# A change to a kernel

A Trainium2 kernel in raw Bass for eight cores. Each change is traced through the code before it is run; then its result is given, and at the end why.

## The inputs

From the reference program:

~~~python
kernel_name = 'mk_adaln_d1_jaxref_1024_f83685'
def setup_inputs(seed: int = 0):
    np.random.seed(seed)
    _w = jnp.asarray
    def _L0_attn_setup():
        import jax, jax.numpy as jnp
        import numpy as np
        B, S, D_IN = (4, 2048, 1024)
        D_Q = D_K = D_V = 1024
        key = jax.random.key(seed)
        ks = jax.random.split(key, 6)
        s = lambda d: 1.0 / np.sqrt(d)
        return {'x': jax.random.normal(ks[0], (B, S, D_IN), dtype=jnp.float32), 'Wk': jax.random.normal(ks[1], (D_K, D_IN), dtype=jnp.float32) * s(D_IN), 'Wq': jax.random.normal(ks[2], (D_Q, D_IN), dtype=jnp.float32) * s(D_IN), 'Wv': jax.random.normal(ks[3], (D_V, D_IN), dtype=jnp.float32) * s(D_IN), 'Wa': jax.random.normal(ks[4], (D_Q, D_K), dtype=jnp.float32) * s(D_K), 'Wb': jax.random.normal(ks[5], (D_V, D_V), dtype=jnp.float32) * s(D_V)}
    _L0_attn_in = _L0_attn_setup()
    def _L0_ffn_setup():
        import jax, jax.numpy as jnp
        import numpy as np
        BITS = 8
        LORA_RANK = 16
        LORA_ALPHA = 32
        SCALING = LORA_ALPHA / LORA_RANK
        def fake_quant_weight(w, bits=BITS):
            qmax = 2.0 ** (bits - 1) - 1
            scale = jnp.max(jnp.abs(w)) / qmax
            wq = jnp.clip(jnp.round(w / scale), -qmax - 1, qmax) * scale
            return w + jax.lax.stop_gradient(wq - w)
        def qat_lora_linear(x, W, b, A, B):
            Wq = fake_quant_weight(W)
            base = jnp.einsum('bsi,oi->bso', x, Wq) + b
            lora = jnp.einsum('bsr,or->bso', jnp.einsum('bsi,ri->bsr', x, A), B)
            return base + SCALING * lora
        key = jax.random.key(seed)
        ks = jax.random.split(key, 9)
        d, f = (1024, 4096)
        s_in = 1.0 / np.sqrt(d)
        s_ff = 1.0 / np.sqrt(f)
        return {'hidden_states': jax.random.normal(ks[0], (4, 2048, d), jnp.float32), 'W_fc': jax.random.normal(ks[1], (f, d), jnp.float32) * s_in, 'b_fc': jnp.zeros((f,), jnp.float32), 'A_fc': jax.random.normal(ks[2], (LORA_RANK, d), jnp.float32) * s_in, 'B_fc': jnp.zeros((f, LORA_RANK), jnp.float32), 'W_proj': jax.random.normal(ks[3], (d, f), jnp.float32) * s_ff, 'b_proj': jnp.zeros((d,), jnp.float32), 'A_proj': jax.random.normal(ks[4], (LORA_RANK, f), jnp.float32) * s_ff, 'B_proj': jnp.zeros((d, LORA_RANK), jnp.float32)}
    _L0_ffn_in = _L0_ffn_setup()
    _L0_c = _w((lambda *s: np.random.randn(*s).astype(np.float32) * 0.05)(4, 1024))
    _L0_wmod = _w((lambda *s: np.random.randn(*s).astype(np.float32) * 0.05)(1024, 6 * 1024) * (1024 ** -0.5))
    _d = {
        "L0_attn_x": _L0_attn_in["x"],
        "L0_attn_Wk": _L0_attn_in["Wk"],
        "L0_attn_Wq": _L0_attn_in["Wq"],
        "L0_attn_Wv": _L0_attn_in["Wv"],
        "L0_attn_Wa": _L0_attn_in["Wa"],
        "L0_attn_Wb": _L0_attn_in["Wb"],
        "L0_ffn_W_fc": _L0_ffn_in["W_fc"],
        "L0_ffn_b_fc": _L0_ffn_in["b_fc"],
        "L0_ffn_A_fc": _L0_ffn_in["A_fc"],
        "L0_ffn_B_fc": _L0_ffn_in["B_fc"],
        "L0_ffn_W_proj": _L0_ffn_in["W_proj"],
        "L0_ffn_b_proj": _L0_ffn_in["b_proj"],
        "L0_ffn_A_proj": _L0_ffn_in["A_proj"],
        "L0_ffn_B_proj": _L0_ffn_in["B_proj"],
        "L0_c": _L0_c,
        "L0_wmod": _L0_wmod,
    }
    _x0 = _d["L0_attn_x"]
    _d["L0_attn_x"] = jax.random.normal(jax.random.fold_in(jax.random.key(seed), 1), (4, 4096, 1024), dtype=_x0.dtype)
    del _x0
    return _d
~~~

## The kernel

This version passes the check below. Parts that the changes do not touch are left out, as marked.

~~~python
import numpy as np
import ml_dtypes
import concourse.bass as bass
import concourse.mybir as mybir
from concourse.bass_utils import run_bass_kernel_spmd
from concourse.alu_op_type import AluOpType as OP
from contextlib import ExitStack
F32 = mybir.dt.float32
BF16 = mybir.dt.bfloat16
AF = mybir.ActivationFunctionType
AX = mybir.AxisListType
S, OWN, D, FF, R = 4096, 2048, 1024, 4096, 16
NCH = 8
NQT = 16
NKT = 32
MAGIC = 12582912.0
SEG = ("sa", "ca", "ga", "sb", "cb", "gb")
SEG_COL = {"sa": 0, "ca": 1, "ga": 2, "sb": 3, "cb": 4, "gb": 5}
MACS = [8, 0, 8, 8, 8] + [0] * 11
AMAX_A = [0, 0, 3, 3, 3, 4, 4, 4, 4] + [0] * 7
AMAX_B = [0, 0, 2, 2, 2, 9, 8, 8, 8] + [0] * 7
QUANT_A = [0] * 10 + [2, 2, 2, 2, 2, 2]
QUANT_B = [0] * 9 + [6, 8, 8, 8, 8, 8, 6]
I_FIN = 9
NQO = 6
LOADS = []
FREED = []
SLOT = []
RING0 = (0, 1, 2, 3, 10, 11, 12, 13, 4, 5, 6, 7)
RING1 = (4, 5, 6, 7, 0, 1, 2, 3)
def _stage(kind, k, sem, count, slot):
    LOADS.append((kind, k))
    FREED.append((sem, count))
    SLOT.append(slot)
def _wm(k, slot):
    _stage("wm", k, "mac", k + 1, slot)
def _x(k, slot):
    _stage("x", k, "xnp" if k % 2 else "xn", k // 2 + 1, slot)
for _c in range(8):
    _stage("wa", _c, "wa", _c + 1, RING0[len(LOADS) % 12])
    _stage("wq", _c, "wq", _c + 1, RING0[len(LOADS) % 12])
for _c in range(8):
    _stage("wk", _c, "wk", _c + 1, RING0[len(LOADS) % 12])
for _k in range(4):
    _x(_k, RING0[len(LOADS) % 12])
for _k in range(16):
    _wm(_k, RING0[len(LOADS) % 12])
    if _k % 4 == 3:
        _x(4 + _k // 4, RING0[len(LOADS) % 12])
for _k in range(8, 32):
    _x(_k, RING1[len(LOADS) % 8])
N_X = len(LOADS)
for _k in range(8):
    _wm(16 + _k, len(LOADS) % 4)
for _c in range(8):
    _stage("wb", _c, "wb", _c + 1, len(LOADS) % 4)
for _c in range(8):
    _stage("wv", _c, "wv", _c + 1, len(LOADS) % 4)
N_START = len(LOADS)
RING = (0, 1, 2, 3, 8, 9)
_n = {"wm": 24, "am": 0, "qz": 0}
def _fill(kind, count):
    for _ in range(count):
        k = _n[kind]
        sem = {"wm": "mac", "am": "amx", "qz": "qz2"}[kind]
        _stage(kind, k, sem, k + 1, RING[(len(LOADS) - N_START) % 6])
        _n[kind] = k + 1
N_IT = []
for _i in range(NQT):
    _fill("am", AMAX_A[_i])
    _fill("qz", QUANT_A[_i])
    if _i == I_FIN:
        for _k in range(4):
            _stage("lo", _k, "lora", _k + 1, RING[(len(LOADS) - N_START) % 6])
    if _i >= 2:
        _fill("wm", MACS[_i])
    _fill("am", AMAX_B[_i])
    _fill("qz", QUANT_B[_i])
    N_IT.append(len(LOADS))
PLACE = {what: n for n, what in enumerate(LOADS)}
BEFORE, USES = [], []
for _m in range(len(LOADS)):
    _same = [j for j in range(_m) if SLOT[j] == SLOT[_m]]
    BEFORE.append(_same[-1] if _same else None)
    USES.append(len(_same) + 1)
SEMS = (
    "ld0", "kset", "silu", "st0", "st1", "st2", "st3", "st4", "st5", "st6", "st7", "st8", "st9", "st10", "st11", "st12", "st13",
    "wa", "wq", "wk", "wv", "wb", "mac", "mpe", "mev", "gbst",
    "t2mm", "t2a", "mmm", "ma", "vmm", "vev",
    "bns", "lnv", "lstd", "rstd", "nmean", "xn", "xnp", "xtr", "kfe", "hown", "qmm", "qev",
    "qb0", "qb1", "qb2", "qb3", "ql0", "ql1",
    "sA", "sB", "mA", "nm", "expA", "expB", "corr", "resc", "linv",
    "trA", "trB", "tAe", "tBe", "pv", "ahv", "aht", "ahe", "op", "x1v", "ln2",
    "xr", "x1s0", "x1s1", "x1s2", "x1s3",
    "gmx", "amx", "amr", "amst", "amg", "fin", "lora", "qz1", "qz2",
    "qf0", "qf1", "qf2", "qf3", "qf4", "qf5", "qp0", "qp1", "qp2", "qp3", "qp4", "qp5",
    "std2", "rs2", "wf0", "wf1", "wf2", "wf3", "wf4", "wf5", "wf6", "wf7",
    "wp0", "wp1", "wp2", "wp3", "gbl", "gbs", "fx0", "fx1", "fxn", "ftr", "fh2",
    "l1mm", "l1e", "fc", "gelu", "l2mm", "l2e", "pj", "pjm", "rl0", "rl1", "radd",
    "outv", "outd0", "outd1",
)
def build():
    nc = bass.Bass("TRN2", target_bir_lowering=False, dynamic_dma_scratch_size=4096)
    def dram(name, shape, dt, kind):
        return nc.dram_tensor(name, shape, dt, kind=kind).ap()
    def din(name, shape, dt=F32):
        return dram(name, shape, dt, "ExternalInput")
    x_in = din("x_in", [S, D])
    ccol_in = din("ccol_in", [128, 8])
    wmod_in = din("wmod_in", [D, 6 * D])
    wk_in = din("wk_in", [D, D])
    wq_in = din("wq_in", [D, D])
    wv_in = din("wv_in", [8, 128, 1024])
    wa_in = din("wa_in", [D, D])
    wbT_in = din("wbT_in", [D, D])
    wfcT_in = din("wfcT_in", [D, FF])
    wpjT_in = din("wpjT_in", [FF, D])
    bfc_in = din("bfc_in", [128, 32])
    bpj_in = din("bpj_in", [1, D])
    lora_in = din("lora_in", [4, 128, 1024])
    idb_in = din("idb_in", [128, 128], BF16)
    out_hbm = dram("out", [OWN, D], F32, "ExternalOutput")
    x1_hbm = dram("x1_sc", [OWN, D], F32, "Internal")
    q_hbm = dram("q_sc", [NQT, 128, NCH, 128], BF16, "Internal")
    wfq_hbm = dram("wfq_sc", [D, FF], BF16, "Internal")
    wpq_hbm = dram("wpq_sc", [FF, D], BF16, "Internal")
    gb_hbm = dram("gb_sc", [1, D], F32, "Internal")
    am_hbm = dram("am_sc", [128, 2], F32, "Internal")
    es = ExitStack()
    def sb(name, cols, dt=F32):
        return es.enter_context(nc.sbuf_tensor(name, [128, cols], dt))
    KF = sb("KF", 32768, BF16)
    VT = sb("VT", 32768, BF16)
    R2 = sb("R2", 8192, BF16)
    R1 = sb("R1", 8192, BF16)
    R3 = sb("R3", 8192, BF16)
    ST = sb("ST", 4096)
    XR = sb("XR", 1024)
    MA = sb("MA", 2048)
    BC = sb("BC", 2304)
    QS = sb("QS", 2048, BF16)
    idb = sb("idb", 128, BF16)
    ones = sb("ones", 128)
    epsc = sb("epsc", 1)
    ccol = sb("ccol", 8)
    scol = sb("scol", 8)
    bfc = sb("bfc", 32)
    cols = {n: sb(n + "_col", 8) for n in ("sa", "ca", "sb", "cb")}
    bst = sb("bst", 24)
    mv = sb("mv", 64)
    std1 = sb("std1", 32)
    rstd1 = sb("rstd1", 32)
    nmr1 = sb("nmr1", 32)
    mv2 = sb("mv2", 32)
    std2 = sb("std2", 16)
    rstd2 = sb("rstd2", 16)
    mcol = sb("mcol", 16)
    lcol = sb("lcol", 16)
    amt = sb("amt", 64)
    amr = sb("amr", 2)
    amg = sb("amg", 2)
    inv = sb("inv", 2)
    inv2 = sb("inv2", 2)
    qsc = sb("qsc", 2)
    def stg(n):
        t = SLOT[n]
        if t < 4:
            return ST[:, t * 1024:(t + 1) * 1024]
        if t < 8:
            return R2[:, (t - 4) * 2048:(t - 3) * 2048].bitcast(F32)
        if t < 10:
            return R3[:, (t - 8) * 2048:(t - 7) * 2048].bitcast(F32)
        return VT[:, 8192 + (t - 10) * 2048:8192 + (t - 9) * 2048].bitcast(F32)
    wa_sb, wq_sb = VT[:, 16384:24576], VT[:, 24576:32768]
    wk_sb, t2_sb = KF[:, 16384:24576], KF[:, 24576:32768]
    wb_sb, wv_sb = R3[:], R1[:]
    m_sb, wvb = R1[:], R1[:]
    alphaA, alphaB, alphaT = R2[:, 0:2048], R2[:, 2048:4096], R2[:, 4096:8192]
    acc = [MA[:, 0:1024], MA[:, 1024:2048]]
    ga_bc = BC[:, 0:1024]
    amb = BC[:, 0:256]
    ah = BC[:, 1024:1536].bitcast(BF16)
    ahT = BC[:, 1536:2048].bitcast(BF16)
    qout = [MA[:, 0:512].bitcast(BF16), MA[:, 512:1024].bitcast(BF16)] + [
        R3[:, 4096 + j * 1024:4096 + (j + 1) * 1024] for j in range(4)]
    afc = BC[:, 0:512].bitcast(BF16)
    bfcB = BC[:, 512:1024].bitcast(BF16)
    apj = BC[:, 2048:2304].bitcast(BF16)
    bpjB = MA[:, 1024:1536].bitcast(BF16)
    l1 = MA[:, 1536:1792].bitcast(BF16)
    l2 = MA[:, 1792:2048].bitcast(BF16)
    hid_tiles = [R2, R1]
    gbs_bc, gbb_bc = ST[:, 2048:3072], ST[:, 3072:4096]
    res = [MA[:, 0:1024], XR[:]]
    tmp = BC[:, 1024:1536]
    def hid(oc):
        return hid_tiles[oc // 16][:, (oc % 16) * 512:(oc % 16 + 1) * 512]
    def q_bank(n):
        return n % 4 if n < 24 else 4 + n % 2
    def tokens_after(n):
        if n < 8:
            return 8 + n // 2 if n % 2 == 1 else None
        return n + 4 if n < 24 else None
    def qring(n):
        t = n % 8
        if t < 4:
            return BC[:, 1024 + t * 256:1024 + (t + 1) * 256].bitcast(BF16)
        return XR[:, (t - 4) * 256:(t - 3) * 256].bitcast(BF16)
    def h2(tb):
        return R3[:, (tb % 2) * 4096:(tb % 2 + 1) * 4096]
    def kf(half, ic, t0, n):
        o = half * 16384 + ic * 2048 + t0
        return KF[:, o:o + n]
    def kf_tile(kt):
        half, t0 = kt // 16, (kt % 16) * 128
        return KF[:, half * 16384:(half + 1) * 16384].rearrange(
            "p (i t) -> p i t", i=8)[:, :, t0:t0 + 128]
    PS = es.enter_context(nc.psum_tensor("PS", [128, 4096], F32))
    def bank(b):
        return PS[:, b * 512:(b + 1) * 512]
    def bankT(b):
        return PS[:, b * 512:(b + 1) * 512].bitcast(BF16)
    pE = PS[:, 0:2048]
    pO = PS[:, 2048:3072]
    BO, BTA, BTB = 4, 6, 7
    COL_BANK = {0: 4, 1: 5, 3: 7, 4: 7}
    sm = {n: es.enter_context(nc.semaphore("s_" + n)) for n in SEMS}
    def st_wait(e, n):
        e.wait_ge(sm["st%d" % SLOT[n]], 16 * USES[n])
    def seg_src(k):
        seg, kc = SEG[k // 8], k % 8
        c0 = SEG_COL[seg] * 1024
        return wmod_in[kc * 128:(kc + 1) * 128, c0:c0 + 1024]
    def w_src(k):
        if k < 32:
            ic, fq = k // 4, k % 4
            return wfcT_in[ic * 128:(ic + 1) * 128, fq * 1024:(fq + 1) * 1024]
        return wpjT_in[(k - 32) * 128:(k - 31) * 128, :]
    def w_dst(k):
        if k < 32:
            ic, fq = k // 4, k % 4
            return wfq_hbm[ic * 128:(ic + 1) * 128, fq * 1024:(fq + 1) * 1024]
        return wpq_hbm[(k - 32) * 128:(k - 31) * 128, :]
    def src_of(kind, k):
        if kind == "wm":
            return seg_src(k)
        if kind == "x":
            return x_in[k * 128:(k + 1) * 128, :]
        if kind in ("am", "qz"):
            return w_src(k)
        if kind == "lo":
            return lora_in[k]
        if kind == "wv":
            return wv_in[k]
        w = {"wa": wa_in, "wq": wq_in, "wk": wk_in, "wb": wbT_in}[kind]
        return w[k * 128:(k + 1) * 128, :]
    def qstore_sem(k):
        return "q%s%d" % ("f" if k < 32 else "p", k % NQO)
    def qstore_count(k):
        return sum(1 for j in range(0 if k < 32 else 32, k + 1) if j % NQO == k % NQO)
    def all_stored(e, ks):
        for j in range(NQO):
            e.wait_ge(sm[qstore_sem(max(k for k in ks if k % NQO == j))],
                      16 * qstore_count(max(k for k in ks if k % NQO == j)))
    with nc.Block() as blk:
        @blk.sync
        def _(e):
            e.dma_start(out=ccol[:], in_=ccol_in).then_inc(sm["ld0"], 16)
            e.dma_start(out=idb[:], in_=idb_in).then_inc(sm["ld0"], 16)
            e.dma_start(out=bfc[:], in_=bfc_in).then_inc(sm["ld0"], 16)
            def load(n):
                if BEFORE[n] is not None:
                    e.wait_ge(sm[FREED[BEFORE[n]][0]], FREED[BEFORE[n]][1])
                if SLOT[n] in (8, 9) and BEFORE[n] is None:
                    e.wait_ge(sm["vmm"], 16)
                e.dma_start(out=stg(n), in_=src_of(*LOADS[n])
                            ).then_inc(sm["st%d" % SLOT[n]], 16)
            n_q = PLACE[("x", 20)]
            for n in range(n_q):
                load(n)
            e.wait_ge(sm["qb0"], 16 * 8)
            for i in range(2):
                e.dma_start(out=QS[:, i * 1024:(i + 1) * 1024], in_=q_hbm[i]
                            ).then_inc(sm["ql%d" % i], 16)
            for n in range(n_q, N_START):
                load(n)
            n = N_START
            for i in range(NQT):
                if i >= 1 and i + 1 < NQT:
                    e.wait_ge(sm["sB"], i)
                    if (i + 1) % 4 == 0:
                        e.wait_ge(sm["qb%d" % ((i + 1) // 4)], 16 * 8)
                    p = (i + 1) % 2
                    e.dma_start(out=QS[:, p * 1024:(p + 1) * 1024], in_=q_hbm[i + 1]
                                ).then_inc(sm["ql%d" % p], 16)
                while n < N_IT[i]:
                    load(n)
                    n += 1
            all_stored(e, range(32))
            e.wait_ge(sm["sB"], NQT)
            e.wait_ge(sm["hown"], 4)
            wf3 = wfq_hbm.rearrange("(i p) f -> p i f", p=128)
            kf3 = KF[:].rearrange("p (i f) -> p i f", i=8)
            def wf_load(j):
                e.dma_start(out=kf3[:, :, j * 512:(j + 1) * 512],
                            in_=wf3[:, :, j * 512:(j + 1) * 512]).then_inc(sm["wf%d" % j], 16)
            def fx_load(kt):
                if kt >= 2:
                    e.wait_ge(sm["fxn"], kt - 1)
                e.dma_start(out=ST[:, (kt % 2) * 1024:(kt % 2 + 1) * 1024],
                            in_=x1_hbm[kt * 128:(kt + 1) * 128, :]
                            ).then_inc(sm["fx%d" % (kt % 2)], 16)
            wf_load(0)
            e.wait_ge(sm["qz2"], 64)
            e.wait_ge(sm["x1s0"], 64)
            fx_load(0)
            fx_load(1)
            wf_load(1)
            e.wait_ge(sm["gbst"], 16)
            e.dma_start(out=gbs_bc, in_=gb_hbm.to_broadcast([128, D])
                        ).then_inc(sm["gbl"], 16)
            e.dma_start(out=gbb_bc, in_=bpj_in.to_broadcast([128, D])).then_inc(sm["gbl"], 16)
            wf_load(2)
            fx_load(2)
            wf_load(3)
            fx_load(3)
            for j in range(4, 8):
                wf_load(j)
            all_stored(e, range(32, 64))
            e.wait_ge(sm["pv"], NQT)
            wp3 = wpq_hbm.rearrange("(h p) o -> p h o", p=128)
            vt3 = VT[:].rearrange("p (h o) -> p h o", h=32)
            for j in range(4):
                e.dma_start(out=vt3[:, j * 8:(j + 1) * 8, :], in_=wp3[:, j * 8:(j + 1) * 8, :]
                            ).then_inc(sm["wp%d" % j], 16)
            for tb in range(4):
                for tt in range(4):
                    kt = tb * 4 + tt
                    s = kt % 2
                    if kt >= 2:
                        e.wait_ge(sm["outd%d" % s], 16 * (kt // 2))
                    if kt == 1:
                        e.wait_ge(sm["x1s3"], 64)
                        e.wait_ge(sm["ln2"], 16)
                    e.dma_start(out=res[s], in_=x1_hbm[kt * 128:(kt + 1) * 128, :]
                                ).then_inc(sm["rl%d" % s], 16)
                    if tb < 3:
                        if tt == 0:
                            e.wait_ge(sm["x1s%d" % (tb + 1)], 64)
                        fx_load(kt + 4)
        @blk.gpsimd
        def _(e):
            e.memset(ones[:], 1.0)
            e.memset(epsc[:], 1e-5).then_inc(sm["kset"], 1)
            def cast(kind, c, dst):
                n = PLACE[(kind, c)]
                st_wait(e, n)
                e.tensor_copy(out=dst[:, c * 1024:(c + 1) * 1024], in_=stg(n)
                              ).then_inc(sm[kind], 1)
            for c in range(8):
                cast("wq", c, wq_sb)
            for c in range(8):
                cast("wk", c, wk_sb)
            e.wait_ge(sm["qmm"], 32)
            for c in range(8):
                cast("wb", c, wb_sb)
            for c in range(8):
                cast("wv", c, wv_sb)
            def quant_store(k):
                e.wait_ge(sm["qz2"], k + 1)
                e.dma_start(out=w_dst(k), in_=qout[k % NQO]).then_inc(sm[qstore_sem(k)], 16)
            qk = 0
            for i in range(NQT + 2):
                t = i - 2
                if i == 5:
                    e.wait_ge(sm["mev"], 6)
                    e.dma_start(out=gb_hbm, in_=ga_bc[0:1, :]).then_inc(sm["gbst"], 16)
                if t >= 0:
                    if t == 0:
                        for b in range(4):
                            e.wait_ge(sm["qb%d" % b], 16 * 8)
                    else:
                        e.wait_ge(sm["x1s%d" % ((t - 1) // 4)], 16 * ((t - 1) % 4 + 1))
                        e.wait_ge(sm["ln2"], t)
                    e.dma_start(out=XR[:], in_=x_in[t * 128:(t + 1) * 128, :]
                                ).then_inc(sm["xr"], 16)
                if i == I_FIN:
                    e.wait_ge(sm["amr"], 2)
                    e.dma_start(out=am_hbm, in_=amr[:]).then_inc(sm["amst"], 16)
                    e.wait_ge(sm["amst"], 16)
                    e.wait_ge(sm["gbst"], 16)
                    e.dma_start(out=amb, in_=am_hbm.rearrange("p m -> (p m)")[None, :]
                                .to_broadcast([128, 256])).then_inc(sm["amg"], 16)
                if t >= 0:
                    e.wait_ge(sm["x1v"], 2 * (t + 1))
                    e.dma_start(out=x1_hbm[t * 128:(t + 1) * 128, :], in_=XR[:]
                                ).then_inc(sm["x1s%d" % (t // 4)], 16)
                if i < NQT:
                    for _j in range(QUANT_A[i] + QUANT_B[i]):
                        quant_store(qk)
                        qk += 1
            e.wait_ge(sm["gbs"], 2)
            for kt in range(16):
                s = kt % 2
                e.wait_ge(sm["rl%d" % s], 16 * (kt // 2 + 1))
                e.tensor_tensor(out=res[s], in0=res[s], in1=gbb_bc, op=OP.add
                                ).then_inc(sm["radd"], 1)
                if kt >= 1:
                    e.wait_ge(sm["outv"], 2 * kt)
                    e.dma_start(out=out_hbm[(kt - 1) * 128:kt * 128, :], in_=res[(kt - 1) % 2]
                                ).then_inc(sm["outd%d" % ((kt - 1) % 2)], 16)
            e.wait_ge(sm["outv"], 32)
            e.dma_start(out=out_hbm[15 * 128:16 * 128, :], in_=res[1]
                        ).then_inc(sm["outd1"], 16)
            e.wait_ge(sm["outd0"], 16 * 8)
            e.wait_ge(sm["outd1"], 16 * 8)
            e.engine_nop()
        @blk.vector
        def _(e):
            def mac(k):
                n = PLACE[("wm", k)]
                seg, kc = k // 8, k % 8
                st_wait(e, n)
                if kc == 0:
                    if seg >= 2:
                        e.wait_ge(sm["mpe"], seg - 1)
                    if k == 0:
                        e.wait_ge(sm["silu"], 1)
                    e.tensor_scalar(out=acc[seg % 2], in0=stg(n), scalar1=scol[:, 0:1],
                                    scalar2=None, op0=OP.mult).then_inc(sm["mac"], 1)
                else:
                    e.wait_ge(sm["mac"], k)
                    e.scalar_tensor_tensor(out=acc[seg % 2], in0=stg(n),
                                           scalar=scol[:, kc:kc + 1], in1=acc[seg % 2],
                                           op0=OP.mult, op1=OP.add).then_inc(sm["mac"], 1)
            def col_evict(seg):
                e.wait_ge(sm["mpe"], seg + 1)
                e.tensor_scalar(out=cols[SEG[seg]][:], in0=bank(COL_BANK[seg])[:, 0:8],
                                scalar1=1.0 if SEG[seg] in ("ca", "cb") else 0.0,
                                scalar2=None, op0=OP.add).then_inc(sm["mev"], 1)
            def gate_evict(seg, nself):
                e.wait_ge(sm["mpe"], seg + 1)
                e.tensor_copy(out=ga_bc, in_=pO).then_inc(sm["gmx"], 1)
                e.wait_ge(sm["gmx"], 3 * nself - 2)
                e.scalar_tensor_tensor(out=acc[seg % 2], in0=ga_bc, scalar=-1.0, in1=ga_bc,
                                       op0=OP.mult, op1=OP.max).then_inc(sm["gmx"], 1)
                e.tensor_scalar(out=ga_bc, in0=ga_bc, scalar1=0.0, scalar2=2.0, op0=OP.is_ge,
                                op1=OP.mult)
                e.wait_ge(sm["gmx"], 3 * nself - 1)
                e.tensor_scalar(out=acc[seg % 2], in0=acc[seg % 2], scalar1=0.25, scalar2=None, op0=OP.max
                                ).then_inc(sm["gmx"], 1)
                e.wait_ge(sm["gmx"], 3 * nself)
                e.scalar_tensor_tensor(out=ga_bc, in0=ga_bc, scalar=-1.0, in1=acc[seg % 2],
                                       op0=OP.add, op1=OP.mult).then_inc(sm["mev"], 1)
            def ln_stats(k):
                n = PLACE[("x", k)]
                st_wait(e, n)
                o = (k % 2) * 12
                e.bn_stats(out=bst[:, o:o + 6], in_=stg(n)[:, 0:512])
                e.bn_stats(out=bst[:, o + 6:o + 12], in_=stg(n)[:, 512:1024]
                           ).then_inc(sm["bns"], 1)
                e.wait_ge(sm["bns"], k + 1)
                e.bn_aggr(out=mv[:, 2 * k:2 * k + 2], in_=bst[:, o:o + 12]).then_inc(sm["lnv"], 1)
# ... lines 464 to 497 left out
                    ln_apply(k - 1)
            for j in range(16):
                mac(j)
                if j % 4 == 3:
                    k = 4 + j // 4
                    ln_stats(k)
                    ln_apply(k - 1)
                if j == 13:
                    col_evict(0)
            ln_apply(7)
            col_evict(1)
            own_block(0)
            for k in range(8, 32):
                ln_stats(k)
                if k > 8:
                    ln_apply(k - 1)
                if k in (9, 14, 21):
                    own_block({9: 1, 14: 2, 21: 3}[k])
            ln_apply(31)
            def amax(k):
                n = PLACE[("am", k)]
                st_wait(e, n)
                e.tensor_reduce(out=amt[:, k:k + 1], in_=stg(n), axis=AX.X, op=OP.max,
                                apply_absolute_value=True).then_inc(sm["amx"], 1)
            def quant1(k):
                n = PLACE[("qz", k)]
                st_wait(e, n)
                e.tensor_scalar(out=stg(n), in0=stg(n), scalar1=inv[:, k // 32:k // 32 + 1],
                                scalar2=MAGIC, op0=OP.mult, op1=OP.add).then_inc(sm["qz1"], 1)
            def scales():
                e.wait_ge(sm["amx"], 64)
                for m in range(2):
                    e.tensor_reduce(out=amr[:, m:m + 1], in_=amt[:, m * 32:(m + 1) * 32],
                                    axis=AX.X, op=OP.max).then_inc(sm["amr"], 1)
            def scales2():
                e.wait_ge(sm["amg"], 16)
                e.tensor_reduce(out=amg[:], in_=amb.rearrange("p (q m) -> p m q", m=2),
                                axis=AX.X, op=OP.max).then_inc(sm["fin"], 1)
                e.wait_ge(sm["fin"], 1)
                e.reciprocal(out=inv2[:], in_=amg[:]).then_inc(sm["fin"], 1)
                e.tensor_scalar(out=qsc[:], in0=amg[:], scalar1=1.0 / 127.0, scalar2=None,
                                op0=OP.mult).then_inc(sm["fin"], 1)
                e.wait_ge(sm["fin"], 2)
                e.tensor_scalar(out=inv[:], in0=inv2[:], scalar1=127.0, scalar2=None,
                                op0=OP.mult).then_inc(sm["fin"], 1)
                e.tensor_scalar(out=inv2[:], in0=inv2[:], scalar1=254.0, scalar2=None,
                                op0=OP.mult).then_inc(sm["fin"], 1)
                e.wait_ge(sm["fin"], 5)
            def lora_ops():
                e.memset(l1, 0.0)
                e.memset(l2, 0.0)
                for k, (dst, w, sc) in enumerate(((afc, 1024, None), (bfcB, 1024, inv2[:, 0:1]),
                                                  (apj, 512, None), (bpjB, 1024, inv2[:, 1:2]))):
                    n = PLACE[("lo", k)]
                    st_wait(e, n)
                    if sc is None:
                        e.tensor_copy(out=dst, in_=stg(n)[:, 0:w]).then_inc(sm["lora"], 1)
                    else:
                        e.tensor_scalar(out=dst, in0=stg(n)[:, 0:w], scalar1=sc, scalar2=None,
                                        op0=OP.mult).then_inc(sm["lora"], 1)
            def head_scale(t):
                e.wait_ge(sm["aht"], t + 1)
                for ic in range(8):
                    i_ = e.tensor_scalar(out=ahT[:, ic * 128:(ic + 1) * 128],
                                         in0=bankT(BTB)[:, ic * 128:(ic + 1) * 128],
                                         scalar1=cols["ca"][:, ic:ic + 1],
                                         scalar2=cols["sa"][:, ic:ic + 1],
                                         op0=OP.mult, op1=OP.add)
                i_.then_inc(sm["ahe"], 1)
            def residual(t):
                e.wait_ge(sm["xr"], 16 * (t + 1))
                for vc in range(2):
                    e.wait_ge(sm["op"], 2 * t + vc + 1)
                    e.tensor_tensor(out=XR[:, vc * 512:(vc + 1) * 512], in0=bank(BO + vc),
                                    in1=XR[:, vc * 512:(vc + 1) * 512], op=OP.add
                                    ).then_inc(sm["x1v"], 1)
                e.wait_ge(sm["x1v"], 2 * t + 2)
                e.bn_stats(out=bst[:, 0:6], in_=XR[:, 0:512])
                e.bn_stats(out=bst[:, 6:12], in_=XR[:, 512:1024]).then_inc(sm["bns"], 1)
                e.wait_ge(sm["bns"], 33 + t)
                e.bn_aggr(out=mv2[:, 2 * t:2 * t + 2], in_=bst[:, 0:12]).then_inc(sm["ln2"], 1)
            def sums(t):
                c, m = (t % 2) * 8, (t % 2) * 8
                e.wait_ge(sm["expB"], t + 1)
                e.scalar_tensor_tensor(out=lcol[:, c + 2:c + 3], in0=lcol[:, c:c + 1],
                                       scalar=mcol[:, m + 4:m + 5], in1=lcol[:, c + 1:c + 2],
                                       op0=OP.mult, op1=OP.add).then_inc(sm["linv"], 1)
                e.wait_ge(sm["linv"], 2 * t + 1)
                e.reciprocal(out=lcol[:, c + 3:c + 4], in_=lcol[:, c + 2:c + 3]
                             ).then_inc(sm["linv"], 1)
            def evict_a(i, g):
                e.wait_ge(sm["trA"], 2 * i + g + 1)
                e.tensor_copy(out=alphaT[:, g * 1024:(g + 1) * 1024], in_=bankT(BTA)
                              ).then_inc(sm["tAe"], 1)
            mk, ak, qk = 16, 0, 0
            for i in range(NQT):
                m = (i % 2) * 8
                if i >= 1:
                    sums(i - 1)
                if i == 5:
                    gate_evict(5, 2)
                if i >= 2:
                    head_scale(i - 2)
                for _j in range(AMAX_A[i]):
                    amax(ak)
                    ak += 1
                for _j in range(QUANT_A[i]):
                    quant1(qk)
                    qk += 1
                if i >= 2:
                    residual(i - 2)
                if i == 3 or i == 4:
                    col_evict(i)
                e.wait_ge(sm["sA"], i + 1)
                e.tensor_reduce(out=mcol[:, m:m + 1], in_=pE, axis=AX.X, op=OP.max, negate=True
                                ).then_inc(sm["mA"], 1)
                if i == 1:
                    gate_evict(2, 1)
                if i == I_FIN:
                    scales2()
                    lora_ops()
                for _j in range(MACS[i]):
                    mac(mk)
                    mk += 1
                for _j in range(AMAX_B[i]):
                    amax(ak)
                    ak += 1
                for _j in range(QUANT_B[i]):
                    quant1(qk)
                    qk += 1
                e.wait_ge(sm["sB"], i + 1)
                e.tensor_reduce(out=mcol[:, m + 2:m + 3], in_=pE, axis=AX.X, op=OP.max,
                                negate=True).then_inc(sm["nm"], 1)
                e.wait_ge(sm["nm"], 3 * i + 1)
                e.tensor_tensor(out=mcol[:, m + 1:m + 2], in0=mcol[:, m:m + 1],
                                in1=mcol[:, m + 2:m + 3], op=OP.min).then_inc(sm["nm"], 1)
                e.wait_ge(sm["nm"], 3 * i + 2)
                e.tensor_tensor(out=mcol[:, m + 3:m + 4], in0=mcol[:, m + 1:m + 2],
                                in1=mcol[:, m:m + 1], op=OP.subtract).then_inc(sm["nm"], 1)
                e.wait_ge(sm["corr"], i + 1)
                e.tensor_scalar(out=alphaA, in0=alphaA, scalar1=mcol[:, m + 4:m + 5],
                                scalar2=None, op0=OP.mult).then_inc(sm["resc"], 1)
                if i == 1:
                    for g in range(16):
                        e.wait_ge(sm["vmm"], (g // 2) * 2 + 2)
                        if g == 0:
                            e.wait_ge(sm["mev"], 3)
                        o = g * 512
                        e.tensor_tensor(out=wvb[:, o:o + 512],
                                        in0=bank((6, 7, 4, 5)[g % 4]),
                                        in1=ga_bc[:, (g % 2) * 512:(g % 2 + 1) * 512], op=OP.mult
                                        ).then_inc(sm["vev"], 1)
                evict_a(i, 0)
                evict_a(i, 1)
                if i == I_FIN - 1:
                    scales()
            sums(15)
            head_scale(14)
            residual(14)
            def ff_norm(kt):
                e.wait_ge(sm["fx%d" % (kt % 2)], 16 * (kt // 2 + 1))
                if kt >= 2:
                    e.wait_ge(sm["ftr"], kt - 1)
                e.tensor_scalar(out=QS[:, (kt % 2) * 1024:(kt % 2 + 1) * 1024],
                                in0=ST[:, (kt % 2) * 1024:(kt % 2 + 1) * 1024],
                                scalar1=mv2[:, 2 * kt:2 * kt + 1], scalar2=rstd2[:, kt:kt + 1],
                                op0=OP.subtract, op1=OP.mult).then_inc(sm["fxn"], 1)
            def ff_evict(kt):
                tb, tt = kt // 4, kt % 4
                e.wait_ge(sm["ftr"], kt + 1)
                if tb >= 2 and tt == 0:
                    e.wait_ge(sm["fc"], 32 * (tb - 1))
                for ic in range(8):
                    o = ic * 512 + tt * 128
                    i_ = e.tensor_scalar(out=h2(tb)[:, o:o + 128],
                                         in0=bankT(BTA + kt % 2)[:, ic * 128:(ic + 1) * 128],
                                         scalar1=cols["cb"][:, ic:ic + 1],
                                         scalar2=cols["sb"][:, ic:ic + 1],
                                         op0=OP.mult, op1=OP.add)
                i_.then_inc(sm["fh2"], 1)
            def ff_l1(tb):
                e.wait_ge(sm["l1mm"], tb + 1)
                e.tensor_copy(out=l1, in_=bank(BTA)).then_inc(sm["l1e"], 1)
            e.wait_ge(sm["qz2"], 64)
            all_stored(e, range(32, 64))
            e.wait_ge(sm["std2"], 1)
            e.reciprocal(out=rstd2[:, 0:14], in_=std2[:, 0:14]).then_inc(sm["rs2"], 1)
            e.wait_ge(sm["rs2"], 1)
            ff_norm(0)
            for kt in range(4):
                if kt + 1 < 4:
                    ff_norm(kt + 1)
                ff_evict(kt)
            ff_l1(0)
            head_scale(15)
            residual(15)
            e.wait_ge(sm["gbl"], 32)
            e.tensor_tensor(out=gbb_bc, in0=gbs_bc, in1=gbb_bc, op=OP.mult).then_inc(sm["gbs"], 1)
            e.wait_ge(sm["gbs"], 1)
            e.tensor_scalar(out=gbs_bc, in0=gbs_bc, scalar1=qsc[:, 1:2], scalar2=None,
                            op0=OP.mult).then_inc(sm["gbs"], 1)
            e.wait_ge(sm["std2"], 2)
            e.reciprocal(out=rstd2[:, 14:16], in_=std2[:, 14:16]).then_inc(sm["rs2"], 1)
            e.wait_ge(sm["rs2"], 2)
            e.wait_ge(sm["gbs"], 2)
            for tb in range(4):
                e.wait_ge(sm["l2mm"], 4 * (tb + 1))
                if tb > 0:
                    e.wait_ge(sm["pj"], 8 * tb)
                for j in range(4):
                    e.tensor_copy(out=l2[32 * j:32 * j + 16, :],
                                  in_=bank(0)[32 * j:32 * j + 16, :]).then_inc(sm["l2e"], 1)
                for tt in range(4):
                    kt = tb * 4 + tt
                    if tb < 3:
                        ff_norm(kt + 4)
                    for vc in range(2):
                        e.wait_ge(sm["pj"], 2 * kt + vc + 1)
                        if kt * 2 + vc > 0:
                            e.wait_ge(sm["outv"], 2 * kt + vc)
                        e.tensor_tensor(out=tmp, in0=bank(BO + vc),
                                        in1=gbs_bc[:, vc * 512:(vc + 1) * 512], op=OP.mult
                                        ).then_inc(sm["pjm"], 1)
                        e.wait_ge(sm["pjm"], 2 * kt + vc + 1)
                        e.wait_ge(sm["radd"], kt + 1)
                        e.tensor_tensor(out=res[kt % 2][:, vc * 512:(vc + 1) * 512], in0=tmp,
                                        in1=res[kt % 2][:, vc * 512:(vc + 1) * 512], op=OP.add
                                        ).then_inc(sm["outv"], 1)
                    if tb < 3:
                        ff_evict(kt + 4)
                if tb < 3:
                    ff_l1(tb + 1)
        @blk.scalar
        def _(e):
            e.wait_ge(sm["ld0"], 48)
            e.activation(out=scol[:], in_=ccol[:], func=AF.Silu).then_inc(sm["silu"], 1)
            def cast(kind, c, dst):
                n = PLACE[(kind, c)]
                st_wait(e, n)
                e.activation(out=dst[:, c * 1024:(c + 1) * 1024], in_=stg(n), func=AF.Copy
                             ).then_inc(sm[kind], 1)
            def std_dev(k):
                e.wait_ge(sm["lnv"], k + 1)
                e.activation(out=std1[:, k:k + 1], in_=mv[:, 2 * k + 1:2 * k + 2], func=AF.Sqrt,
                             bias=epsc[:, 0:1]).then_inc(sm["lstd"], 1)
            def keys(k):
                e.wait_ge(sm["xtr"], k + 1)
                if k == 16:
                    e.wait_ge(sm["mmm"], 16)
                e.activation(out=kf_tile(k),
                             in_=bankT(BTA + k % 2).rearrange("p (i t) -> p i t", i=8),
                             func=AF.Copy).then_inc(sm["kfe"], 1)
            def ln_apply(k):
                n = PLACE[("x", k)]
                st_wait(e, n)
                e.wait_ge(sm["nmean"], k // 2 + 1)
                if k == 17:
                    e.wait_ge(sm["t2mm"], 16)
                e.activation(out=VT[:, k * 1024:(k + 1) * 1024], in_=stg(n), func=AF.Identity,
                             scale=rstd1[:, k:k + 1], bias=nmr1[:, k:k + 1]
                             ).then_inc(sm["xnp"], 1)
            def queries(n):
                oc = n % 8
                e.wait_ge(sm["qmm"], n + 1)
                if n >= 8 and n % 8 == 0:
                    e.wait_ge(sm["qb%d" % (n // 8 - 1)], 16 * 8)
                e.activation(out=qring(n), in_=bank(q_bank(n)), func=AF.Copy,
                             scale=cols["ca"][:, oc:oc + 1]).then_inc(sm["qev"], 1)
            def query_store(n):
                b, oc = n // 8, n % 8
                e.wait_ge(sm["qev"], n + 1)
                e.dma_start(out=q_hbm[b * 4:(b + 1) * 4, :, oc, :].rearrange("a p q -> p a q"),
                            in_=qring(n).rearrange("p (a q) -> p a q", a=4)
                            ).then_inc(sm["qb%d" % b], 16)
            def fold1(g):
                e.wait_ge(sm["t2mm"], g + 1)
                e.activation(out=t2_sb[:, g * 512:(g + 1) * 512], in_=bank(g % 8), func=AF.Copy
                             ).then_inc(sm["t2a"], 1)
            def fold2(g):
                e.wait_ge(sm["mmm"], g + 1)
                e.activation(out=m_sb[:, g * 512:(g + 1) * 512], in_=bank(g % 6), func=AF.Copy
                             ).then_inc(sm["ma"], 1)
# ... lines 780 to 807 left out
            def next_tokens(k):
                if k + 3 < 32:
                    std_dev(k + 3)
                if k + 2 < 32 and k % 2 == 1:
                    ln_apply(k + 2)
                keys(k)
# ... lines 814 to 823 left out
            def evict_b(i, g):
                e.wait_ge(sm["trB"], 2 * i + g + 1)
                o = 2048 + g * 1024
                e.activation(out=alphaT[:, o:o + 1024], in_=bankT(BTA), func=AF.Copy
                             ).then_inc(sm["tBe"], 1)
            def quant2(k):
                e.wait_ge(sm["qz1"], k + 1)
                if k >= NQO:
                    e.wait_ge(sm[qstore_sem(k - NQO)], 16 * qstore_count(k - NQO))
                if k == 0:
                    e.wait_ge(sm["mev"], 6)
                e.activation(out=qout[k % NQO], in_=stg(PLACE[("qz", k)]), func=AF.Copy,
                             bias=-MAGIC).then_inc(sm["qz2"], 1)
            def heads(i):
                c = (i % 2) * 8
                e.wait_ge(sm["pv"], i + 1)
                e.wait_ge(sm["linv"], 2 * i + 2)
                if i >= 1:
                    e.wait_ge(sm["aht"], i)
                e.activation(out=ah, in_=pO, func=AF.Copy, scale=lcol[:, c + 3:c + 4]
                             ).then_inc(sm["ahv"], 1)
            qk = 0
            for i in range(NQT):
                m, c = (i % 2) * 8, (i % 2) * 8
                if i >= 1:
# ... lines 849 to 915 left out
        def _(e):
            def mm(out, lhsT, rhs, k, n):
                return e.matmul(out=out, lhsT=lhsT, rhs=rhs, start=(k == 0), stop=(k == n - 1))
            def t2(g, c):
                kc, h = g // 2, g % 2
                return mm(bank(g % 8), wa_sb[:, c * 1024 + kc * 128:c * 1024 + (kc + 1) * 128],
                          wq_sb[:, c * 1024 + h * 512:c * 1024 + (h + 1) * 512], c, 8)
# ... lines 923 to 934 left out
            def tokens(k):
                e.wait_ge(sm["xnp" if k % 2 else "xn"], k // 2 + 1)
                if k == 0:
                    e.wait_ge(sm["ld0"], 48)
                if k >= 2:
                    e.wait_ge(sm["kfe"], k - 1)
                for ic in range(8):
                    i_ = e.transpose(out=bankT(BTA + k % 2)[:, ic * 128:(ic + 1) * 128],
                                     in_=VT[:, k * 1024 + ic * 128:k * 1024 + (ic + 1) * 128],
                                     identity=idb[:])
                i_.then_inc(sm["xtr"], 1)
# ... lines 946 to 958 left out
            def mod_cols(seg):
                e.wait_ge(sm["mac"], 8 * (seg + 1))
                for ic in range(8):
                    i_ = e.matmul(out=bank(COL_BANK[seg])[:, ic:ic + 1],
                                  lhsT=acc[seg % 2][:, ic * 128:(ic + 1) * 128],
                                  rhs=ones[:, 0:1], start=True, stop=True)
                i_.then_inc(sm["mpe"], 1)
            def mod_gate(seg):
                e.wait_ge(sm["mac"], 8 * (seg + 1))
                for h in range(2):
                    i_ = e.matmul(out=bank(BO + h), lhsT=ones[:],
                                  rhs=acc[seg % 2][:, h * 512:(h + 1) * 512],
                                  start=True, stop=True)
                i_.then_inc(sm["mpe"], 1)
            def vfold(ic):
                for h in range(2):
                    b_ = (6, 7, 4, 5)[(2 * ic + h) % 4]
                    for c in range(8):
                        i_ = mm(bank(b_),
                                wv_sb[:, ic * 1024 + c * 128:ic * 1024 + (c + 1) * 128],
                                wb_sb[:, c * 1024 + h * 512:c * 1024 + (h + 1) * 512], c, 8)
                    i_.then_inc(sm["vmm"], 1)
# ... lines 981 to 1007 left out
            def scores(i, half, part):
                p = i % 2
                for oc in (2 * part, 2 * part + 1):
                    for jb in range(4):
                        i_ = mm(bank(jb), QS[:, p * 1024 + oc * 128:p * 1024 + (oc + 1) * 128],
                                kf(half, oc, jb * 512, 512), oc, 8)
                if part == 3:
                    i_.then_inc(sm["sB" if half else "sA"], 1)
            def flip(alpha, g, sem):
                for j in range(8):
                    jb = g * 8 + j
                    i_ = e.transpose(out=bankT(BTA)[:, j * 128:(j + 1) * 128],
                                     in_=alpha[:, jb * 128:(jb + 1) * 128], identity=idb[:])
                i_.then_inc(sm[sem], 1)
            def values(i, j0, j1):
                for jc in range(j0, j1):
                    for vc in range(2):
                        i_ = mm(bank(BO + vc), alphaT[:, jc * 128:(jc + 1) * 128],
                                VT[:, jc * 1024 + vc * 512:jc * 1024 + (vc + 1) * 512], jc, 32)
                if j1 == 32:
                    i_.then_inc(sm["pv"], 1)
            def heads_t(t):
                e.wait_ge(sm["ahv"], t + 1)
                for ic in range(8):
                    i_ = e.transpose(out=bankT(BTB)[:, ic * 128:(ic + 1) * 128],
                                     in_=ah[:, ic * 128:(ic + 1) * 128], identity=idb[:])
                i_.then_inc(sm["aht"], 1)
            def out_proj(t):
                e.wait_ge(sm["ahe"], t + 1)
                for vc in range(2):
                    for ic in range(8):
                        i_ = mm(bank(BO + vc), ahT[:, ic * 128:(ic + 1) * 128],
                                wvb[:, ic * 1024 + vc * 512:ic * 1024 + (vc + 1) * 512], ic, 8)
                    i_.then_inc(sm["op"], 1)
            e.wait_ge(sm["qev"], 24)
            e.wait_ge(sm["kfe"], 16)
            for i in range(NQT):
                e.wait_ge(sm["ql%d" % (i % 2)], 16 * (i // 2 + 1))
                if i == 5:
# ... lines 1047 to 1117 left out
            def ff_tokens(kt):
                e.wait_ge(sm["fxn"], kt + 1)
                if kt >= 2:
                    e.wait_ge(sm["fh2"], kt - 1)
                for ic in range(8):
                    i_ = e.transpose(out=bankT(BTA + kt % 2)[:, ic * 128:(ic + 1) * 128],
                                     in_=QS[:, (kt % 2) * 1024 + ic * 128:
                                            (kt % 2) * 1024 + (ic + 1) * 128], identity=idb[:])
                i_.then_inc(sm["ftr"], 1)
            def ff_l1(tb):
                e.wait_ge(sm["fh2"], 4 * (tb + 1))
                if tb == 0:
                    e.wait_ge(sm["lora"], 4)
                for ic in range(8):
                    i_ = mm(bank(BTA), afc[:, ic * 128:(ic + 1) * 128],
                            h2(tb)[:, ic * 512:(ic + 1) * 512], ic, 8)
                i_.then_inc(sm["l1mm"], 1)
# ... lines 1135 to 1210 left out
_NC_CACHE = {}
def _get_nc():
    if "nc" not in _NC_CACHE:
        _NC_CACHE["nc"] = build()
    return _NC_CACHE["nc"]
def kernel(L0_attn_x, L0_attn_Wk, L0_attn_Wq, L0_attn_Wv, L0_attn_Wa, L0_attn_Wb,
           L0_ffn_W_fc, L0_ffn_b_fc, L0_ffn_A_fc, L0_ffn_B_fc, L0_ffn_W_proj,
           L0_ffn_b_proj, L0_ffn_A_proj, L0_ffn_B_proj, L0_c, L0_wmod):
    def f32(a):
        return np.ascontiguousarray(np.asarray(a, dtype=np.float32))
# ... lines 1221 to 1223 left out
    a_pj, b_pjB = f32(L0_ffn_A_proj), f32(L0_ffn_B_proj)
    lora = np.zeros((4, 128, 1024), np.float32)
    for j in range(4):
        for ic in range(8):
            lora[0, :, ic * 128 + 32 * j:ic * 128 + 32 * j + R] = \
                a_fc[:, ic * 128:(ic + 1) * 128].T
        for g in range(8):
            oc = 4 * g + j
            lora[1, 32 * j:32 * j + R, g * 128:(g + 1) * 128] = \
                b_fcB[oc * 128:(oc + 1) * 128, :].T
    for hc in range(32):
        lora[2, :, hc * 16:(hc + 1) * 16] = a_pj[:, hc * 128:(hc + 1) * 128].T
    for j in range(4):
        lora[3, 32 * j:32 * j + R, :] = b_pjB.T
    common = {
        "wmod_in": f32(L0_wmod),
# ... lines 1240 to 1248 left out
        "bpj_in": f32(np.asarray(L0_ffn_b_proj).reshape(1, D)),
        "lora_in": lora,
        "idb_in": np.eye(128, dtype=ml_dtypes.bfloat16),
    }
# ... lines 1253 to 1269 left out
~~~

## The check

Each version is built for the chip and then run in the instruction-level simulator with its race detector on. The run must end, and the outputs must be finite and agree with the reference within bounds. A version can fail by a data race, a semaphore race, a deadlock, NaN or inf, wrong values, a read of memory that it has not written, or a refusal by the build. The simulator fills memory that was never written with NaN and refuses most reads of bytes that still belong to an earlier tile.

## Change 1, to the kernel above

~~~diff
--- before.py
+++ after.py
@@ -69,13 +69,13 @@
 for _i in range(NQT):
     _fill("am", AMAX_A[_i])
     _fill("qz", QUANT_A[_i])
-    if _i == I_FIN:
-        for _k in range(4):
-            _stage("lo", _k, "lora", _k + 1, RING[(len(LOADS) - N_START) % 6])
     if _i >= 2:
         _fill("wm", MACS[_i])
     _fill("am", AMAX_B[_i])
     _fill("qz", QUANT_B[_i])
+    if _i == NQT - 1:
+        for _k in range(4):
+            _stage("lo", _k, "lora", _k + 1, RING[(len(LOADS) - N_START) % 6])
     N_IT.append(len(LOADS))
 PLACE = {what: n for n, what in enumerate(LOADS)}
 BEFORE, USES = [], []
@@ -615,7 +615,6 @@
                     gate_evict(2, 1)
                 if i == I_FIN:
                     scales2()
-                    lora_ops()
                 for _j in range(MACS[i]):
                     mac(mk)
                     mk += 1
@@ -651,6 +650,7 @@
                 evict_a(i, 1)
                 if i == I_FIN - 1:
                     scales()
+            lora_ops()
             sums(15)
             head_scale(14)
             residual(14)
~~~

### Trace

1. The hunks.
   - Hunk 1 moves staging of `lo` 0..3 from i = 9 to the end of i = 15. It touches `LOADS`, `SLOT`, `FREED`, `PLACE`, `N_IT` and the ring slots (ST, R3).
   - Hunk 2 removes `lora_ops()` from vector iteration 9.
   - Hunk 3 calls it after the vector loop, before `sums(15)`. It writes l1, l2, afc, bfcB, apj, bpjB (BC, MA), reads four stage slots and increments `lora`.

2. Slots of the moved loads. The ring is `RING = (0, 1, 2, 3, 8, 9)`, indexed by `(len(LOADS) - N_START) % 6`.
   - am: AMAX_A sums to 25 and AMAX_B to 39, together 64.
   - wm for i >= 2: 8+8+8 = 24.
   - qz: QUANT_A sums to 12 and QUANT_B to 6+40+6 = 52, together 64.
   - So 152 loads precede `lo` 0, and 152 % 6 = 2. `lo` 0 takes slot 2, `lo` 1 slot 3, `lo` 2 slot 8, `lo` 3 slot 9.
   - The two loads before them, offsets 150 and 151, are qz 62 and 63 in slots 0 and 1.

3. Do the four loads wait correctly for their slots? The earlier users of slots 2, 3, 8, 9 are offsets 146..149, which are qz 58..61. `load` waits for `qz2` at 59, 60, 61, 62. Those quant2 instructions need only earlier qz loads, so no cycle arises. `USES` is recomputed by the table, so `st_wait` in `lora_ops` asks for the right count. This part closes.

4. Do the new write times of the destinations collide?
   - afc and bfcB lie in BC[0:1024], shared with ga_bc and amb. The gate folding is at i = 1 and i = 5, its store is waited for through `gbst` before amb is loaded, and amb is read in `scales2` at i = 9 on the same engine.
   - apj is BC[2048:2304], beyond ahT, which ends at 2048.
   - bpjB, l1 and l2 are MA[1024:2048], which is acc[1]. Its last user is gate 5, at i = 5; `qout` uses only MA[0:1024].
   - inv2 is final after `e.wait_ge(sm["fin"], 5)`.
   - PE's first use waits at `e.wait_ge(sm["lora"], 4)` in `ff_l1(0)`, which vector reaches without needing that matmul.

   No fault is found among the destinations.

5. What next writes slots 8 and 9? They are R3[0:4096], which is h2(0). Its writer is vector's `ff_evict(0..3)`, later in the same stream than the `lora_ops` reads, and qout[2..5] start at R3 column 4096. That ordering is on one engine's queue, which the Trainium skill describes as strict FIFO for VectorE, and several semaphore waits on later work lie between.

6. What next writes slots 2 and 3? They are ST[:, 2048:3072] and ST[:, 3072:4096], exactly `gbs_bc, gbb_bc`. Sync fills them with `e.dma_start(out=gbs_bc, in_=gb_hbm.to_broadcast([128, D])` and then the gbb_bc load. Is either ordered after vector's reads of `lo` 0 and `lo` 1? Sync's waits before it, after issuing the `lo` loads, are:
   - `all_stored(e, range(32))`
   - `sB` >= 16
   - `hown` >= 4
   - `qz2` >= 64
   - `x1s0` >= 64
   - `gbst` >= 16

   None is `lora`, and none is `st2` or `st3`. Before the change, `qz2` >= 64 covered every last occupant of ST; now slots 2 and 3 are last occupied by `lo`, freed by `lora`.

7. Could one of those waits imply `lora` indirectly? `quant1(63)` on vector is in QUANT_B of iteration 15, before `e.wait_ge(sm["sB"], i + 1)`. Scalar's `quant2(63)` needs `qz1` >= 64 and the store of qz 57. The scalar loop's placement of it is left out. `sB` = 16 comes from PE's second-half scores, before vector's nm, corr, resc and both `evict_a(15, ·)`, and `lora_ops` comes only after those. `x1s0` concerns tokens 0..3 and `gbst` is from i = 5. No printed line makes any of these depend on `lora_ops`.

8. The two writers of slot 2 also clash. The `lo` 0 DMA and the gbs_bc DMA are both issued from sync, with no wait on `st2` between them. The Trainium skill (DMA) states that two DMAs through the same engine are not ordered, and only the completion semaphore orders them. So write against write is unordered for ST[2048:3072], and likewise for `lo` 1 against gbb_bc.

9. Remaining effects. fx_load(0) and fx_load(1) write slots 0 and 1, whose last occupants qz 62 and 63 are covered by `qz2` >= 64. A bad interleaving would put gate or bias rows into afc and bfcB, giving wrong values. That outcome depends on timing, while the missing order is there on any schedule.

10. Weighing. The certain fault is the unordered overlap in ST[2048:4096]: DMA writes of gbs_bc and gbb_bc against vector's reads of `lo` 0 and 1, and against the `lo` DMA writes themselves. Deadlock and build refusal have no support. Forecast: the race detector should report a data race on ST.

Verdict before the run: it fails with a data race (chance of passing: 4 in 100).

### Result

The version failed with a data race.

~~~text
RaceCondition: Single-core race (core 0)
WRITE(ST) without proper synchronization with prior op WRITE(ST) that updates s_st2 to 624, but this WRITE only waited on s_st2 >= 608. Both are SDMA packets (numbered per (queue, engine) ring, over the whole run, in the order their producers registered them): prior is packets on HWDGE queue of SP (qSPDynamicHW) engines 0,1,2,3,4,5,6,7,8,9,10,11,12,13,14,15 (#267 on engine 0); current is packets on HWDGE queue of SP (qSPDynamicHW) engines 0,1,2,3,4,5,6,7,8,9,10,11,12,13,14,15 (#275 on engine 0): same ring (engine 0), but no packet from #267 up to (not including) #275 carries DMB or WB, and a b [cut]
Prior Instruction I-568 :  SP DMACopy out=[dt.float32@ST_set+2048:[[4096, 128], [1, 1024]]] in=[dt.float32@lora_in_set:[[1024, 128], [1, 1024]]] queue=qSPDynamicHW mode=Copy oob_is_err=True cce_op=AluOpType.bypass single_packet=False ant_dge_precooked=True  update:S[s_st2]+=16
Current Instruction I-590 :  SP DMACopy out=[dt.float32@ST_set+2048:[[4096, 128], [1, 1024]]] in=[dt.float32@gb_sc_set:[[0, 128], [1, 1024]]] queue=qSPDynamicHW mode=Copy oob_is_err=True cce_op=AluOpType.bypass single_packet=False ant_dge_precooked=True  update:S[s_gbl]+=16
~~~

## Trying a fix

Steps 6 and 8 found it: I-568 is the `lo` 0 load, raising `s_st2` to 624, and I-590 the `gbs_bc` load, covered only to 608. Sync must wait for `lora`; one wait before `gbs_bc` also covers `lo` 1 under `gbb_bc`.

~~~diff
--- before.py
+++ after.py
@@ -318,4 +318,5 @@
             wf_load(1)
             e.wait_ge(sm["gbst"], 16)
+            e.wait_ge(sm["lora"], 4)
             e.dma_start(out=gbs_bc, in_=gb_hbm.to_broadcast([128, D])
                         ).then_inc(sm["gbl"], 16)
~~~

Vector raises `lora` only after waiting for each load and reading its slot, so the new wait orders both DMA writes and reads before `gbs_bc` and `gbb_bc`. Vector needs no later sync load to reach `lora_ops`, and the four `lo` loads and `fx_load(0)`, `fx_load(1)` are already issued. A cycle through left-out scalar or PE lines, or a hidden race on BC or MA, is the remaining risk and looks small. Chance of passing: 90 in 100.

The patched version passed the check.

The run confirms that the wait removes the reported race and hides no deadlock; the patched version was not run on a chip. It cures the fault and keeps the late staging. A count of 4 is more than these columns need: by the code `lora` >= 2 covers `lo` 0 and 1. It gives up issuing `wf_load(2)` before `lora_ops`; `fx_load(2)` waited for the later `ff_norm(0)` anyway. No other printed place needs mending.

## Why change 1 failed

In the kernel before the change `lo` came at i = 9; the later qz loads in its slots waited on `lora`, and `qz2` >= 64 covered the last six loads. The rule is the Trainium skill's, on its DMA page: a later DMA's write is not ordered after an earlier DMA's write, even through the same engine and queue; a wait for the earlier one's completion orders them. So a chip could be harmed, for example by `lo` 0 landing late over the gate row (not run).

The trace in hindsight. Steps 6 and 8 decided it: no wait on `lora` or `st2`, and two unordered sync DMAs into ST[2048:3072].

Step 3 is false in "need only earlier qz loads": `quant2` also waits for the store of qz k - 6 through `qstore_sem(k - NQO)`; still no cycle arises.

Step 9 is false in "giving wrong values" for gate or bias rows in afc and bfcB: the inputs make `B_fc` and `b_proj` zeros, so those overwrites would likely change nothing (`b_fcB` is set in left-out lines). The harmful order is `lo` landing over gbs_bc.

Step 7 leaned on left-out scalar placement; the message settles that no wait implied the `lo` DMA. The vector-read pair is not named by the message; it is likely a second race, and the patched version's `lora` wait covers it.

To carry over. When a staged load is moved to the end of a slot ring, check that whoever next writes the slot's bytes is ordered after that load and its reads, by a wait on its consumer semaphore or by one that implies it, because a wait that covered the former last occupant may no longer cover the new one.
